# A change to a kernel

A Trainium2 kernel in Tile for eight cores. Each change is traced through the code before it is run; then its result is given, and at the end why.

## The inputs

From the reference program:

~~~python
kernel_name = 'mk_seq_postln_d1_jaxref_r4_d93ed7'
~~~

The reference program's inputs, by name, type and shape, before any split over the cores:

~~~text
L0_attn_x: bfloat16 [2, 2048, 256]
L0_attn_w_dw: bfloat16 [256, 3]
L0_attn_w_pw: bfloat16 [256, 256]
L0_attn_w_qkv: bfloat16 [768, 256]
L0_attn_w_o: bfloat16 [256, 256]
L0_attn_w_gate: bfloat16 [256, 256]
L0_attn_b_gate: bfloat16 [256]
L0_attn_ln_g: bfloat16 [256]
L0_attn_ln_b: bfloat16 [256]
L0_attn_w_moe_gate: bfloat16 [4, 256]
L0_attn_w1: bfloat16 [4, 1024, 256]
L0_attn_b1: bfloat16 [4, 1024]
L0_attn_w2: bfloat16 [4, 256, 1024]
L0_attn_b2: bfloat16 [4, 256]
L0_ffn_W_router: bfloat16 [256, 8]
L0_ffn_b_router: bfloat16 [8]
L0_ffn_W1: bfloat16 [8, 256, 1024]
L0_ffn_b1: bfloat16 [8, 1024]
L0_ffn_W2: bfloat16 [8, 1024, 256]
L0_ffn_b2: bfloat16 [8, 256]
~~~

## The kernel

This version passes the check below.

~~~python
import numpy as np
import ml_dtypes
import concourse.bass as bass
from concourse import mybir
from concourse.libnrt import PhysicalAddress, logical_to_physical_core_id
from concourse.kernels.custom_comms.operand import get_peer_info
BF = mybir.dt.bfloat16
F32 = mybir.dt.float32
I32 = mybir.dt.int32
U32 = mybir.dt.uint32
ACT = mybir.ActivationFunctionType
ALU = mybir.AluOpType
AX = mybir.AxisListType
ENGT = mybir.EngineType
NOSYNC = mybir.DependencyInfo(mybir.DependencyClass.NoSync, mybir.DependencyReason.DATA)
ALL8 = [list(range(8))]
NPBF = ml_dtypes.bfloat16
T = 512
NB = 4
D = 256
HB = 2
HT = 256
def input_shard_spec():
    return {
        "L0_attn_w1": (("core_a", "core_b"), "hbm", None),
        "L0_attn_w2": (("core_a", "core_b"), None, "hbm"),
    }
def _tables():
    inv = 1.0 / 10000.0 ** (np.arange(0, 16, 2, dtype=np.float64) / 16)
    pos = np.arange(2048, dtype=np.float64)
    th = pos[None, :] * inv[:, None]
    d = np.arange(128)
    i = (d % 16) // 2
    cos = np.cos(th)[i]
    sin = np.sin(th)[i]
    cs = np.zeros((4, 128, 2, T), np.float32)
    for r in range(4):
        cs[r, :, 0] = cos[:, r * T : (r + 1) * T]
        cs[r, :, 1] = sin[:, r * T : (r + 1) * T]
    bd = np.zeros((128, 8, 17), np.float32)
    for p in range(128):
        bd[p, p // 16] = 1.0
    bd = bd.reshape(128, 136)
    causal = (np.arange(128)[:, None] <= np.arange(128)[None, :]).astype(np.float32)
    ident = np.eye(128)
    z = np.zeros((128, 128))
    rot = np.zeros((128, 128))
    for q in range(64):
        rot[2 * q + 1, 2 * q] = -1.0
        rot[2 * q, 2 * q + 1] = 1.0
    id2 = np.concatenate([ident, rot], axis=1)
    con1 = np.concatenate(
        [np.tile(causal, (1, 4)), np.tile((causal - 1) * 1e30, (1, 4)), bd, bd], axis=1
    )
    con2 = np.concatenate(
        [
            z, ident, z,
            np.triu(np.ones((128, 128)), 1),
            np.ones((128, 128)),
            np.arange(1, 257)[None, :].repeat(128, 0),
            np.stack([np.arange(1, 129), np.zeros(128)], 1)[:, None, :].repeat(8, 1).reshape(128, 16),
            np.stack([np.arange(129, 257), np.zeros(128)], 1)[:, None, :].repeat(8, 1).reshape(128, 16),
        ],
        axis=1,
    )
    even = ((d // 16) % 2 == 0).astype(np.float32)
    conf = np.concatenate([ident, np.arange(8)[None, :].repeat(128, 0)], axis=1).astype(np.float32)
    pc = np.zeros((8, 128, 12), np.float32)
    for p in range(8):
        pc[p, :, 0] = 0.0 if p % 4 == 0 else 1.0
        pc[p, :, 1] = 1.0 - pc[p, :, 0]
        pc[p, :, 2] = even
        pc[p, :, 3] = 1 - even
        for r in range(8):
            pc[p, :, 4 + r] = 1.0 if (r // 4 == p // 4 and r < p) else 0.0
    return cs.astype(NPBF), id2.astype(NPBF), con1.astype(NPBF), con2.astype(NPBF), conf, pc
def _peer(arm, q):
    ph = logical_to_physical_core_id(arm.logical - arm.logical % 8 + q, arm.node_id_4)
    return PhysicalAddress.from_phys(ph, node_id=arm.node_id_4)
def _engines(src, dst):
    return bin(get_peer_info(src, dst).peer_dma_mask).count("1")
def kernel(tc, ins, outs):
    from contextlib import ExitStack
    with ExitStack() as es:
        _body(tc, ins, outs, es)
def _body(tc, ins, outs, es):
    nc = tc.nc
    V, S, G, PE = nc.vector, nc.scalar, nc.gpsimd, nc.tensor
    cs_np, id_np, con1_np, con2_np, conf_np, pc_np = _tables()
    cs_d = nc.inline_tensor(cs_np.reshape(4 * 128, 2 * T), name="cs_tab")
    id_d = nc.inline_tensor(id_np, name="id_tab")
    con1_d = nc.inline_tensor(con1_np, name="con1_tab")
    con2_d = nc.inline_tensor(con2_np, name="con2_tab")
    conf_d = nc.inline_tensor(conf_np, name="conf_tab")
    pc_d = nc.inline_tensor(pc_np.reshape(8 * 128, 12), name="pc_tab")
    cp = es.enter_context(tc.sbuf_pool(name="cp", bufs=1))
    wk = es.enter_context(tc.sbuf_pool(name="wk", bufs=2))
    ps = es.enter_context(tc.psum_pool(name="ps", bufs=1))
    def ct(shape, dt, name, tag=None):
        return cp.tile(shape, dt, name=name, tag=tag or name)
    def wt(shape, dt, name, tag=None, bufs=2):
        return wk.tile(shape, dt, name=name, tag=tag or name, bufs=bufs)
    def pmm(shape, dt=F32):
        return ps.tile(shape, dt, name="mm", tag="mm", bufs=3)
    turns = {"tr": 0, "acc": 0}
    def pone(name, i, shape, dt=F32):
        return ps.tile(shape, dt, name=name + str(i), tag=name + str(i), bufs=1)
    def ptr(shape, dt=BF):
        turns["tr"] ^= 1
        return pone("tr", turns["tr"], shape, dt)
    def pacc(shape, dt=F32):
        turns["acc"] ^= 1
        return pone("acc", turns["acc"], shape, dt)
    def pfa(shape, dt=F32):
        return ps.tile(shape, dt, name="fa", tag="fa", bufs=1)
    def behind(m, first):
        tc.add_manual_dep(m.ins, first.ins.name, NOSYNC, reason="first write of the bank")
    pid = nc.sync.partition_id()
    x = ins["L0_attn_x"].rearrange("b t d -> (b t) d")
    idt = ct([128, 256], BF, "idt")
    nc.scalar.dma_start(out=idt[:], in_=id_d[:, :])
    x_tok = ct([128, NB, D], BF, "x_tok")
    nc.sync.dma_start(out=x_tok[:], in_=x[bass.ds(pid * T, T), :].rearrange("(b p) d -> p b d", p=128))
    wpn = ct([128, 2, D], BF, "wpn")
    nc.scalar.dma_start(out=wpn[:], in_=ins["L0_attn_w_pw"].rearrange("(b p) d -> p b d", p=128))
    wdw = ct([128, 2, 3], BF, "wdw")
    nc.gpsimd.dma_start(out=wdw[:], in_=ins["L0_attn_w_dw"].rearrange("(k p) j -> p k j", p=128))
    x_h = ct([3, D], BF, "x_h")
    nc.sync.dma_start(out=x_h[:], in_=x[bass.ds((pid * T + 4093) % 4096, 3), :])
    wqn = ct([128, 6, D], BF, "wqn", "wqn")
    nc.scalar.dma_start(out=wqn[:], in_=ins["L0_attn_w_qkv"].rearrange("(b p) d -> p b d", p=128))
    pc = ct([128, 12], F32, "pc")
    nc.sync.dma_start(out=pc[:], in_=pc_d[bass.ds(pid * 128, 128), :])
    w1s = ct([128, 4, D], BF, "w1s")
    nc.sync.dma_start(out=w1s[:], in_=ins["L0_attn_w1"].rearrange("a (b p) d -> p (a b) d", p=128))
    cs = ct([128, 2, T], BF, "cs")
    nc.sync.dma_start(out=cs[:].rearrange("p a t -> p (a t)"), in_=cs_d[bass.ds((pid % 4) * 128, 128), :])
    w2s = ct([128, 2, 512], BF, "w2s")
    nc.sync.dma_start(out=w2s[:], in_=ins["L0_attn_w2"].rearrange("a (k p) f -> p (a k) f", p=128))
    con1 = ct([128, 1296], BF, "con1")
    nc.sync.dma_start(out=con1[:], in_=con1_d[:, :])
    won = ct([128, 2, D], BF, "won")
    nc.sync.dma_start(out=won[:], in_=ins["L0_attn_w_o"].rearrange("(b p) d -> p b d", p=128))
    wgn = ct([128, 2, D], BF, "wgn")
    nc.sync.dma_start(out=wgn[:], in_=ins["L0_attn_w_gate"].rearrange("(b p) d -> p b d", p=128))
    bg = ct([128, D], BF, "bg")
    G.memset(bg[:], 0.0)
    nc.sync.dma_start(out=bg[0:1, :], in_=ins["L0_attn_b_gate"].rearrange("(a d) -> a d", a=1))
    vr = ct([128, 128], BF, "vr")
    G.memset(vr[:], 0.0)
    nc.sync.dma_start(out=vr[112:114, :], in_=ins["L0_attn_ln_g"].rearrange("(f p) -> f p", p=128))
    nc.sync.dma_start(out=vr[114:116, :], in_=ins["L0_attn_ln_b"].rearrange("(f p) -> f p", p=128))
    nc.sync.dma_start(out=vr[0:32, :], in_=ins["L0_attn_b1"].rearrange("e (f p) -> (e f) p", p=128))
    nc.sync.dma_start(out=vr[32:96, :], in_=ins["L0_ffn_b1"].rearrange("e (f p) -> (e f) p", p=128))
    nc.sync.dma_start(out=vr[116:124, :], in_=ins["L0_attn_w_moe_gate"].rearrange("e (f p) -> (e f) p", p=128))
    b2a = ct([128, D], BF, "b2a")
    G.memset(b2a[:], 0.0)
    nc.sync.dma_start(out=b2a[0:4, :], in_=ins["L0_attn_b2"][:, :])
    b2f = ct([128, D], BF, "b2f")
    G.memset(b2f[:], 0.0)
    nc.sync.dma_start(out=b2f[0:8, :], in_=ins["L0_ffn_b2"][:, :])
    con2 = ct([128, 928], BF, "con2")
    nc.sync.dma_start(out=con2[:], in_=con2_d[:, :])
    conf = ct([128, 136], F32, "conf")
    nc.sync.dma_start(out=conf[:], in_=conf_d[:, :])
    wr_b = ct([128, 2, 8], BF, "wr_b")
    nc.sync.dma_start(out=wr_b[:], in_=ins["L0_ffn_W_router"].rearrange("(k p) e -> p k e", p=128))
    br_b = ct([128, 8], BF, "br_b")
    nc.sync.dma_start(out=br_b[:], in_=ins["L0_ffn_b_router"].rearrange("(a d) -> a d", a=1).to_broadcast([128, 8]))
    ident = idt[:, 0:128]
    rot = idt[:, 128:256]
    cmask = con1[:, 0:512]
    negm = con1[:, 512:1024]
    bd2 = con1[:, 1024:1296]
    ones_r0 = con1[:, 0:128]
    id0 = con2[:, 0:384]
    tri = con2[:, 384:512]
    ones128 = con2[:, 512:640]
    iota1 = con2[:, 640:896]
    tokc = con2[:, 896:928].rearrange("p (a e two) -> p a e two", a=2, two=2)
    identf = conf[:, 0:128]
    iota8 = conf[:, 128:136]
    hm0, hm1 = pc[:, 0:1], pc[:, 1:2]
    even, odd = pc[:, 2:3], pc[:, 3:4]
    rmask = pc[:, 4:12]
    zbf = ct([128, 512], BF, "zbf")
    V.memset(zbf[:], 0.0)
    nhalf = ct([128, 2], F32, "nhalf")
    V.memset(nhalf[:], -0.5)
    va = ct([128, NB, 16, 17], BF, "va")
    G.memset(va[:].rearrange("p b h m -> p (b h m)"), 1.0)
    wu = pfa([128, 512])
    for _ in range(10):
        PE.matmul(wu[:], zbf[:, 0:128], zbf[:], start=True, stop=True)
    wdf = ct([128, 2, 3], F32, "wdf")
    V.tensor_copy(wdf[:], wdw[:])
    wpd = ct([128, 3, 2, D], BF, "wpd")
    tp = ptr([128, 2, 2, 128])
    for k in range(2):
        for b in range(2):
            PE.transpose(tp[:, k, b, :], wpn[:, b, k * 128 : k * 128 + 128], ident)
    for k in range(2):
        for j in range(3):
            src = tp[:, k].rearrange("p b t -> p (b t)")
            if (k * 3 + j) % 2 == 0:
                V.tensor_scalar(wpd[:, j, k, :], src, wdf[:, k, j : j + 1], None, ALU.mult)
            else:
                S.activation(wpd[:, j, k, :], src, ACT.Copy, scale=wdf[:, k, j : j + 1])
    wqT = ct([128, 2, 768], BF, "wqT", "wqT")
    wrT = ct([128, 2, 512], BF, "wrT")
    def qkw(which):
        lo = which * 2
        for mat, dst, eng in ((ident, wqT, V.tensor_copy), (rot, wrT, S.copy)):
            if which == 2 and mat is rot:
                continue
            tp = ptr([128, 2, 2, 128], F32)
            for k in range(2):
                for b in range(2):
                    PE.matmul(tp[:, k, b, :], wqn[:, lo + b, k * 128 : k * 128 + 128], mat, start=True, stop=True)
            eng(dst[:, :, lo * 128 : lo * 128 + 256], tp[:].rearrange("p k b t -> p k (b t)"))
    xT = ct([128, 2, 515], BF, "xT", "xT")
    tp = ptr([128, 2, NB, 128])
    for k in range(2):
        for b in range(NB):
            PE.transpose(tp[:, k, b, :], x_tok[:, b, k * 128 : k * 128 + 128], ident)
    V.tensor_copy(xT[:, 0, 3:515], tp[:, 0].rearrange("p b t -> p (b t)"))
    S.copy(xT[:, 1, 3:515], tp[:, 1].rearrange("p b t -> p (b t)"))
    tp = ptr([128, 2, 4])
    for k in range(2):
        PE.transpose(tp[:, k, 0:3], x_h[0:3, k * 128 : k * 128 + 128], ident[0:3, 0:3])
    V.tensor_scalar(xT[:, :, 0:3], tp[:, :, 0:3], hm0, None, ALU.mult)
    qkw(1)
    x1T = ct([128, 2, 513], BF, "x1T")
    for c0, n in ((0, 257), (257, 256)):
        for m in range(2):
            p_ = pmm([128, 257])
            for k in range(2):
                for j in range(3):
                    PE.matmul(p_[:, 0:n], wpd[:, j, k, m * 128 : m * 128 + 128], xT[:, k, c0 + j : c0 + j + n], start=(k == 0 and j == 0), stop=False)
            PE.matmul(p_[:, 0:n], ident, xT[:, m, c0 + 2 : c0 + 2 + n], start=False, stop=True)
            (S.copy if m == 0 else V.tensor_copy)(x1T[:, m, c0 : c0 + n], p_[:, 0:n])
    h1c = wt([128, 2], F32, "h1c")
    V.tensor_scalar(h1c[:], x1T[:, :, 0], hm0, None, ALU.mult)
    V.scalar_tensor_tensor(x1T[:, :, 0], x1T[:, :, 1], hm1, h1c[:], ALU.mult, ALU.add)
    wsh = ct([128, 2, 1024], BF, "wsh")
    W8a = ct([128, 8, 1024], BF, "W8a")
    W8b = ct([128, 8, 1024], BF, "W8b")
    def share(i):
        tp = ptr([128, 1024])
        if i == 0:
            for k in range(2):
                for fb in range(4):
                    PE.transpose(tp[:, k * 512 + fb * 128 : k * 512 + fb * 128 + 128], w1s[:, fb, k * 128 : k * 128 + 128], ident)
        else:
            for fb in range(4):
                for k in range(2):
                    PE.transpose(tp[:, fb * 256 + k * 128 : fb * 256 + k * 128 + 128], w2s[:, k, fb * 128 : fb * 128 + 128], ident)
        V.tensor_copy(wsh[:, i, 0:512], tp[:, 0:512])
        S.copy(wsh[:, i, 512:1024], tp[:, 512:1024])
    def share_send(i):
        dst = (W8a, W8b)[i]
        with tc.collective(replica_groups=ALL8, shared_outs=[dst[:]], sems=1) as cc:
            inc = cc.remote_dma_broadcast_einops(dst[:], wsh[:, i, :], remote_sem=cc.sems[0], repeat="R p f -> S p R f")
            cc.wait_inc(cc.sems[0], inc, acquire=[dst[:]])
    share(0)
    share_send(0)
    qkw(2)
    qkw(0)
    share(1)
    qT = ct([128, 2, T], BF, "qT", "qT")
    kT = ct([128, 2, T], BF, "kT")
    kTm = ct([128, 2, 2, T], BF, "kTm", "kTm")
    def feat(which, dst):
        for c in range(2):
            off = which * 256 + c * 128
            p0 = pmm([128, T])
            for k in range(2):
                PE.matmul(p0[:], wqT[:, k, off : off + 128], x1T[:, k, 1:513], start=(k == 0), stop=(k == 1))
            p1 = pmm([128, T])
            for k in range(2):
                PE.matmul(p1[:], wrT[:, k, off : off + 128], x1T[:, k, 1:513], start=(k == 0), stop=(k == 1))
            t0 = wt([128, T], BF, "rp0", None, 4)
            V.tensor_tensor(t0[:], p0[:], cs[:, 0, :], ALU.mult)
            p1c = wt([128, T], BF, "rp1", None, 3)
            S.copy(p1c[:], p1[:])
            t1 = wt([128, T], BF, "rpt")
            V.tensor_tensor(t1[:], p1c[:], cs[:, 1, :], ALU.mult)
            z = wt([128, T], BF, "rpz")
            V.tensor_tensor(z[:], t0[:], t1[:], ALU.add)
            zm = wt([128, T], BF, "rpm")
            V.tensor_scalar(zm[:], z[:], 0.0, None, ALU.min)
            ez = wt([128, T], BF, "rpe")
            S.activation(ez[:], zm[:], ACT.Exp)
            zp = wt([128, T], BF, "rpp")
            S.activation(zp[:], z[:], ACT.Relu)
            V.tensor_tensor(dst[:, c, :], zp[:], ez[:], ALU.add)
    feat(1, kT)
    for b in range(NB):
        p_ = pacc([128, D])
        for k in range(2):
            PE.matmul(p_[:], x1T[:, k, 1 + b * 128 : 129 + b * 128], wqT[:, k, 512:768], start=(k == 0), stop=(k == 1))
        S.copy(va[:, b, :, 0:16], p_[:].rearrange("p (h m) -> p h m", m=16))
    kt = ct([128, NB, D], BF, "kt", "kt")
    tp = ptr([128, NB, 2, 128])
    for b in range(NB):
        for c in range(2):
            PE.transpose(tp[:, b, c, :], kT[:, c, b * 128 : b * 128 + 128], ident)
    V.tensor_copy(kt[:, 0:2].rearrange("p b d -> p (b d)"), tp[:, 0:2].rearrange("p b c t -> p (b c t)"))
    S.copy(kt[:, 2:4].rearrange("p b d -> p (b d)"), tp[:, 2:4].rearrange("p b c t -> p (b c t)"))
    def state(n):
        p_ = pacc([128, 2, 136])
        for c in range(2):
            for b in range(n):
                PE.matmul(p_[:, c, :], kt[:, b, c * 128 : c * 128 + 128], va[:, b, c * 8 : c * 8 + 8, :].rearrange("p h m -> p (h m)"), start=(b == 0), stop=(b == n - 1))
        return p_
    p_ = state(NB)
    stm = wt([128, 272], F32, "stm", bufs=1)
    V.tensor_tensor(stm[:], p_[:].rearrange("p c f -> p (c f)"), bd2, ALU.mult)
    snd = ct([128, 34], F32, "snd")
    V.tensor_reduce(snd[:].rearrange("p (c m) -> p c m", c=2), stm[:].rearrange("p (c h m) -> p c m h", c=2, m=17), AX.X, ALU.add)
    rcv = ct([128, 8, 34], F32, "rcv")
    with tc.collective(replica_groups=ALL8, shared_outs=[rcv[:]], sems=1) as cc:
        inc = cc.remote_dma_broadcast_einops(rcv[:], snd[:], remote_sem=cc.sems[0], repeat="R p f -> S p R f")
        cc.wait_inc(cc.sems[0], inc, acquire=[rcv[:]])
    share_send(1)
    feat(0, qT)
    for c in range(2):
        V.tensor_scalar(kTm[:, 0, c, :], kT[:, c, :], even, None, ALU.mult)
        V.tensor_scalar(kTm[:, 1, c, :], kT[:, c, :], odd, None, ALU.mult)
    sl = ct([128, 3, 272], BF, "sl", "wqn")
    for j in range(3):
        p_ = state(j + 1)
        V.tensor_tensor(sl[:, j, :], p_[:].rearrange("p c f -> p (c f)"), bd2, ALU.mult)
    woT = ct([128, 2, D], BF, "woT")
    wgT = ct([128, 2, D], BF, "wgT")
    for src, dst, sc in ((wgn, wgT, 1.0), (won, woT, 0.5)):
        tp = ptr([128, 2, 2, 128])
        for k in range(2):
            for b in range(2):
                PE.transpose(tp[:, k, b, :], src[:, b, k * 128 : k * 128 + 128], ident)
        S.activation(dst[:].rearrange("p k e -> p (k e)"), tp[:].rearrange("p k b t -> p (k b t)"), ACT.Copy, scale=sc)
    vc = ct([128, 128], F32, "vc")
    tp = ptr([128, 128])
    PE.transpose(tp[:], vr[:], ident)
    V.tensor_copy(vc[:], tp[:])
    wmg = ct([128, 2, 4], BF, "wmg")
    V.tensor_copy(wmg[:], tp[:, 116:124].rearrange("p (e k) -> p k e", k=2))
    wr = ct([128, 2, 8], F32, "wr")
    V.tensor_copy(wr[:], wr_b[:])
    br = ct([128, 8], F32, "br")
    V.tensor_copy(br[:], br_b[:])
    dT = ct([128, 2, T], BF, "dT", "w1s")
    G.tensor_tensor(dT[:], x1T[:, :, 1:513], x1T[:, :, 0:512], ALU.subtract)
    gate = ct([128, NB, D], BF, "gate", "w2s")
    for b in range(NB):
        p_ = pmm([128, D])
        for k in range(2):
            PE.matmul(p_[:], dT[:, k, b * 128 : b * 128 + 128], wgT[:, k, :], start=(k == 0), stop=False)
        PE.matmul(p_[:], ones_r0, bg[:], start=False, stop=True)
        S.activation(gate[:, b, :], p_[:], ACT.Tanh, scale=0.5)
    x2 = ct([128, NB, D], F32, "x2")
    hT = ct([128, 2, T], BF, "hT", "xT")
    gw = ct([128, NB, 4], F32, "gw")
    acc = ct([128, NB, D], F32, "acc")
    gwp = ct([128, NB, 128], BF, "gwp")
    G.memset(gwp[:].rearrange("p b e -> p (b e)"), 0.0)
    def rstd(mv, n):
        rs = wt([128, n], F32, "brs%d" % n)
        V.tensor_scalar(rs[:], mv, 1e-5, None, ALU.add)
        G.tensor_tensor(rs[:], rs[:], nhalf[:, 0:n], ALU.pow)
        return rs
    def stats(mv, src):
        st = wt([128, 6], F32, "bst")
        V.bn_stats(st[:], src)
        V.bn_aggr(mv, st[:])
    A = {}
    def blk(b):
        return slice(b * 128, b * 128 + 128)
    def scores(b):
        bs = blk(b)
        sT = wt([128, 4, 512], BF, "sT", "st4", 4)
        for i in range(4):
            p_ = pmm([128, 4, 128])
            soft = i % 2 == 1
            if soft:
                PE.matmul(p_[:].rearrange("p a t -> p (a t)"), ident, negm, start=True, stop=False, skip_group_check=True)
            for c in range(2):
                for j in range(2):
                    PE.matmul(p_[:, c * 2 + j, :], kTm[32 * i : 32 * i + 32, j, c, bs], qT[32 * i : 32 * i + 32, c, bs], start=not soft, stop=True, skip_group_check=True)
            if soft:
                S.activation(sT[:, i, :], p_[:].rearrange("p a t -> p (a t)"), ACT.Relu)
            else:
                V.tensor_tensor(sT[:, i, :], p_[:].rearrange("p a t -> p (a t)"), cmask, ALU.mult)
        A["sT", b] = sT
    for b in range(NB):
        scores(b)
    rw = wt([128, 8, 34], F32, "stm", bufs=1)
    V.tensor_tensor(rw[:], rcv[:], rmask.unsqueeze(2).to_broadcast([128, 8, 34]), ALU.mult)
    pre = wt([128, 34], F32, "pre")
    V.tensor_reduce(pre[:], rw[:].rearrange("p r m -> p m r"), AX.X, ALU.add)
    sp = ct([128, 272], BF, "sp")
    for c in range(2):
        V.tensor_tensor(
            sp[:, c * 136 : c * 136 + 136].rearrange("p (h m) -> p h m", m=17),
            bd2[:, 0:136].rearrange("p (h m) -> p h m", m=17),
            pre[:, c * 17 : c * 17 + 17].unsqueeze(1).to_broadcast([128, 8, 17]),
            ALU.mult,
        )
    w1f = ct([128, 16, 1024], BF, "w1f")
    w2f = ct([128, 64, D], BF, "w2f")
    V.tensor_copy(w1f[0:1, :, 0], W8b[0:1, 7, 0:16])
    V.tensor_copy(w2f[0:1, 0:64:8, 0], W8b[0:1, 6, 0:8])
    for e in range(8):
        nc.sync.dma_start(out=w1f[:, e * 2 : e * 2 + 2, :], in_=ins["L0_ffn_W1"][e].rearrange("(k p) f -> p k f", p=128))
        nc.sync.dma_start(out=w2f[:, e * 8 : e * 8 + 8, :], in_=ins["L0_ffn_W2"][e].rearrange("(b p) d -> p b d", p=128))
    def values(b):
        bs = blk(b)
        sT = A["sT", b]
        av = (pacc if b % 2 == 0 else pfa)([128, 272])
        first = PE.matmul(av[:], ident, zbf[:, 0:272], start=True, stop=False, skip_group_check=True)
        if b > 0:
            for c in range(2):
                PE.matmul(av[:, c * 136 : c * 136 + 136], qT[:, c, bs], sl[:, b - 1, c * 136 : c * 136 + 136], start=False, stop=False, skip_group_check=True)
        for i in range(4):
            for c in range(2):
                for j in range(2):
                    h = c * 8 + i * 2 + j
                    PE.matmul(av[:, h * 17 : h * 17 + 17], sT[:, i, (c * 2 + j) * 128 : (c * 2 + j) * 128 + 128], va[:, b, h, :], start=False, stop=False, skip_group_check=True)
        for c in range(2):
            PE.matmul(av[:, c * 136 : c * 136 + 136], qT[:, c, bs], sp[:, c * 136 : c * 136 + 136], start=False, stop=(c == 1), skip_group_check=True)
        avv = av[:].rearrange("p (h m) -> p h m", m=17)
        rd = wt([128, 16], F32, "rd")
        V.tensor_scalar(rd[:], avv[:, :, 16], 1e-6, None, ALU.add)
        V.reciprocal(rd[:], rd[:])
        at = wt([128, 16, 16], BF, "at")
        V.tensor_tensor(at[:], avv[:, :, 0:16], rd[:].unsqueeze(2).to_broadcast([128, 16, 16]), ALU.mult)
        A["at", b] = at
    def output(b):
        at = A["at", b]
        tp = ptr([128, 2, 128])
        for k in range(2):
            PE.transpose(tp[:, k, :], at[:].rearrange("p h m -> p (h m)")[:, k * 128 : k * 128 + 128], ident)
        aT = wt([128, 2, 128], BF, "aT")
        S.copy(aT[:], tp[:])
        po = pmm([128, 2, D])
        for k in range(2):
            PE.matmul(po[:, 0, :], aT[:, k, :], woT[:, k, :], start=(k == 0), stop=(k == 1), skip_group_check=True)
        for k in range(2):
            PE.matmul(po[:, 1, k * 128 : k * 128 + 128], x1T[:, k, 1 + b * 128 : 129 + b * 128], ident, start=True, stop=True, skip_group_check=True)
        go = wt([128, D], F32, "go", "rpz")
        V.scalar_tensor_tensor(go[:], gate[:, b, :], 1.0, po[:, 0, :], ALU.add, ALU.mult)
        V.tensor_tensor(x2[:, b, :], go[:], po[:, 1, :], ALU.add)
        if b % 2 == 0:
            A["mv", b // 2] = wt([128, 2, 2], F32, "bmv")
        stats(A["mv", b // 2][:, b % 2, :], x2[:, b, :])
    def hidden(hf):
        mv = A["mv", hf]
        rs = rstd(mv[:, :, 1], 2)
        nb = wt([128, 2], F32, "nb")
        V.scalar_tensor_tensor(nb[:], mv[:, :, 0], -1.0, rs[:], ALU.mult, ALU.mult)
        for i in range(2):
            b = hf * HB + i
            bs = blk(b)
            xh = wt([128, D], BF, "xh")
            if i == 0:
                S.activation(xh[:], x2[:, b, :], ACT.Identity, bias=nb[:, i : i + 1], scale=rs[:, i : i + 1])
            else:
                V.tensor_scalar(xh[:], x2[:, b, :], rs[:, i : i + 1], nb[:, i : i + 1], ALU.mult, ALU.add)
            tp = ptr([128, 2, 128])
            for k in range(2):
                PE.transpose(tp[:, k, :], xh[:, k * 128 : k * 128 + 128], ident)
            V.tensor_scalar(hT[:, 0, bs], tp[:, 0, :], vc[:, 112:113], vc[:, 114:115], ALU.mult, ALU.add)
            S.activation(hT[:, 1, bs], tp[:, 1, :], ACT.Identity, bias=vc[:, 115:116], scale=vc[:, 113:114])
    def gating(hf):
        b0 = hf * HB
        bb = slice(b0, b0 + 2)
        lp = ptr([128, 2, 4], F32)
        for i in range(2):
            for k in range(2):
                PE.matmul(lp[:, i, :], hT[:, k, (b0 + i) * 128 : (b0 + i) * 128 + 128], wmg[:, k, :], start=(k == 0), stop=(k == 1))
        mx = wt([128, 2], F32, "mx")
        V.tensor_reduce(mx[:], lp[:], AX.X, ALU.max)
        lg = wt([128, 2, 4], F32, "lg")
        V.tensor_tensor(lg[:], lp[:], mx[:].unsqueeze(2).to_broadcast([128, 2, 4]), ALU.subtract)
        th = wt([128, 2, 4], F32, "th")
        S.activation(th[:], lg[:], ACT.Tanh, scale=0.5)
        de = wt([128, 2, 4], F32, "de")
        V.tensor_scalar(de[:], th[:], -1.0, 1.0, ALU.mult, ALU.add)
        V.reciprocal(de[:], de[:])
        ex = wt([128, 2, 4], F32, "ex")
        V.scalar_tensor_tensor(ex[:], th[:], 1.0, de[:], ALU.add, ALU.mult)
        sm = wt([128, 2], F32, "sm")
        V.tensor_reduce(sm[:], ex[:], AX.X, ALU.add)
        V.reciprocal(sm[:], sm[:])
        V.tensor_tensor(gw[:, bb, :], ex[:], sm[:].unsqueeze(2).to_broadcast([128, 2, 4]), ALU.mult)
        V.tensor_copy(gwp[:, bb, 0:4], gw[:, bb, :])
        tp = ptr([128, 2, 128])
        for i in range(2):
            PE.transpose(tp[:, i, :], gwp[:, b0 + i, :], ident)
        gT = wt([128, 2, 128], BF, "gT")
        S.copy(gT[:], tp[:])
        p_ = pmm([128, 2, D])
        for i in range(2):
            PE.matmul(p_[:, i, :], gT[:, i, :], b2a[:], start=True, stop=False)
            PE.matmul(p_[:, i, :], ident, x_tok[:, b0 + i, :], start=False, stop=True)
        for i in range(2):
            V.tensor_tensor(acc[:, b0 + i, :], p_[:, i, :], x2[:, b0 + i, :], ALU.add)
    H = {}
    def moe_up(m, c):
        hf, e = divmod(m, 4)
        t0 = hf * HT
        if c == 0:
            H[m] = wt([128, 8, HT], BF, "hid", "st4", 4)
        hid = H[m]
        p_ = pmm([128, 2, HT])
        for u in range(2):
            fb = c * 2 + u
            R, fi = 2 * e + fb // 4, fb % 4
            for k in range(2):
                PE.matmul(p_[:, u, :], W8a[:, R, k * 512 + fi * 128 : k * 512 + fi * 128 + 128], hT[:, k, t0 : t0 + HT], start=(k == 0), stop=(k == 1))
        for u in range(2):
            fb = c * 2 + u
            S.activation(hid[:, fb, :], p_[:, u, :], ACT.Silu, bias=vc[:, e * 8 + fb : e * 8 + fb + 1])
    def moe_down(m, c):
        hf, e = divmod(m, 4)
        if c == 0:
            H["y", m] = pacc([128, 2, D])
        hid, y = H[m], H["y", m]
        i = c // 2
        b = hf * HB + i
        for fb in range(c % 2 * 4, c % 2 * 4 + 4):
            R, fi = 2 * e + fb // 4, fb % 4
            PE.matmul(y[:, i, :], hid[:, fb, i * 128 : i * 128 + 128], W8b[:, R, fi * 256 : fi * 256 + 256], start=(fb == 0), stop=(fb == 7))
        if c == 3 and m < 7:
            for i in range(2):
                moe_acc(m, i)
    def moe_acc(m, i):
        hf, e = divmod(m, 4)
        b = hf * HB + i
        V.scalar_tensor_tensor(acc[:, b, :], H["y", m][:, i, :], gw[:, b, e : e + 1], acc[:, b, :], ALU.mult, ALU.add)
    x3 = ct([128, NB, D], F32, "x3", "kTm")
    x3b = ct([128, NB, D], BF, "x3b", "qT")
    wgt = ct([128, NB, 8], F32, "wgt")
    mine = ct([128, NB, D], BF, "mine", "kt")
    ENG = {"P": (PE, ENGT.PE), "A": (S, ENGT.Activation), "V": (V, ENGT.DVE)}
    yTs = ct([128, 3, 2, HT], BF, "yTs", "wqT")
    G.memset(yTs[:].rearrange("p i a b -> p (i a b)"), 0.0)
    TW = ct([128, 2, 2, 8, 2], BF, "TW")
    for hf in range(2):
        G.tensor_copy(TW[:, hf], tokc)
    regs = {}
    for key, (eng, _) in ENG.items():
        one = eng.alloc_register("one" + key)
        eng.reg_mov(one, 1)
        two = eng.alloc_register("two" + key)
        eng.reg_mov(two, 2)
        st = eng.alloc_register("st" + key)
        eng.reg_mov(st, 256 if key == "A" else 128)
        regs[key] = (one, two, st)
    def hold(n):
        for _ in range(n):
            yield
    def normed(hf, dst, lag):
        b0 = hf * HB
        mv = wt([128, 2, 2], F32, "bmv2")
        for i in range(2):
            stats(mv[:, i, :], acc[:, b0 + i, :])
            yield
        rs = rstd(mv[:, :, 1], 2)
        yield from hold(3 + 2 * lag)
        for i in range(2):
            V.tensor_scalar(dst[:, b0 + i, :], acc[:, b0 + i, :], mv[:, i, 0:1], rs[:, i : i + 1], ALU.subtract, ALU.mult)
            yield
    def route(hf, q, bank):
        b0 = hf * HB
        lag = hf
        if hf == 1:
            for i in range(2):
                moe_acc(7, i)
                yield
        yield from normed(hf, x3, lag)
        m8 = wt([128, 2, 8], F32, "m8")
        i8 = wt([128, 2, 8], U32, "i8")
        yield from hold(lag)
        tpf = bank([128, 2, 2, 128], F32)
        for i in range(2):
            b = b0 + i
            G.tensor_copy(x3b[:, b, :], x3[:, b, :])
            for k in range(2):
                PE.transpose(tpf[:, i, k, :], x3[:, b, k * 128 : k * 128 + 128], identf)
        yield from hold(1 + lag)
        x3Tf = wt([128, 2, 2, 128], F32, "x3Tf", "rpt")
        S.copy(x3Tf[:].rearrange("p a b c -> p (a b c)"), tpf[:].rearrange("p a b c -> p (a b c)"))
        yield
        yield
        lp = bank([128, 2, 8], F32)
        for i in range(2):
            for k in range(2):
                PE.matmul(lp[:, i, :], x3Tf[:, i, k, :], wr[:, k, :], start=(k == 0), stop=(k == 1))
        yield from hold(1 + 2 * lag)
        lo = wt([128, 2, 8], F32, "lo")
        V.tensor_tensor(lo[:], lp[:], br[:].unsqueeze(1).to_broadcast([128, 2, 8]), ALU.add)
        for i in range(2):
            V.max(m8[:, i, :], lo[:, i, :])
        yield
        df = wt([128, 2], F32, "df")
        V.tensor_tensor(df[:], m8[:, :, 1], m8[:, :, 0], ALU.subtract)
        for i in range(2):
            V.max_index(i8[:, i, :], m8[:, i, :], lo[:, i, :])
        i8f = wt([128, 2, 2], F32, "i8f")
        V.tensor_copy(i8f[:], i8[:, :, 0:2])
        yield
        tt = wt([128, 2], F32, "tt")
        S.activation(tt[:], df[:], ACT.Tanh, scale=0.5)
        yield from hold(1 + lag)
        ww = wt([128, 2, 2], F32, "ww")
        V.tensor_scalar(ww[:, :, 1], tt[:], 0.5, 0.5, ALU.mult, ALU.add)
        V.tensor_scalar(ww[:, :, 0], tt[:], -0.5, 0.5, ALU.mult, ALU.add)
        yield
        wa = wt([128, 2, 2, 8], F32, "wa")
        for j in range(2):
            for i in range(2):
                V.tensor_scalar(wa[:, j, i, :], iota8, i8f[:, i, j : j + 1], ww[:, i, j : j + 1], ALU.is_equal, ALU.mult)
            yield
        V.tensor_tensor(wgt[:, b0 : b0 + 2, :], wa[:, 0], wa[:, 1], ALU.add)
        M = wt([128, 2, 8], BF, "M")
        V.tensor_scalar(M[:], wgt[:, b0 : b0 + 2, :], 0.0, None, ALU.is_gt)
        V.tensor_copy(TW[:, hf, :, :, 1], wgt[:, b0 : b0 + 2, :])
        V.tensor_copy(gwp[:, b0 : b0 + 2, 0:8], wgt[:, b0 : b0 + 2, :])
        yield
        yield
        cr = bank([128, 3, 8], F32)
        first = PE.matmul(cr[:, 0:2, :].rearrange("p a e -> p (a e)"), tri, M[:].rearrange("p a e -> p (a e)"), start=True, stop=False, skip_group_check=True)
        behind(PE.matmul(cr[:, 1, :], ones128, M[:, 0, :], start=False, stop=False, skip_group_check=True), first)
        for i in range(2):
            behind(PE.matmul(cr[:, 2, :], ones128, M[:, i, :], start=False, stop=(i == 1), skip_group_check=True), first)
        yield from hold(1 + lag)
        cnt = wt([1, 16], I32, "cnt")
        V.tensor_scalar(cnt[:, 0:8], cr[0:1, 2, :], 1.0, None, ALU.max)
        ov = wt([1, 8], F32, "ov")
        V.tensor_scalar(ov[:], cr[0:1, 2, :], 128.0, 127.0, ALU.is_gt, ALU.mult)
        V.tensor_scalar(cnt[:, 8:16], ov[:], 1.0, None, ALU.add)
        r1 = wt([128, 2, 8], F32, "r1")
        V.scalar_tensor_tensor(r1[:], cr[:, 0:2, :], 1.0, M[:], ALU.add, ALU.mult)
        q["r1"] = r1
        wtp = bank([128, 2, 128], BF)
        for i in range(2):
            PE.transpose(wtp[:, i, :], gwp[:, b0 + i, :], ident)
        yield
        q["wT"] = wt([128, 2, 128], BF, "wT", "gT")
        S.copy(q["wT"][:], wtp[:])
        yield
        sh = {}
        q.update(sh=sh, hf=hf)
        for key in "VAP":
            eng, et = ENG[key]
            one, two, st = regs[key]
            _, v = nc.values_load_multi_w_load_instructions(cnt[0:1, 0:16], engines=(et,), min_val=1, max_val=256, skip_runtime_bounds_check_because="counts of 256 tokens, at least one")
            r0 = hf * 16
            for g in range(0, 8, 4):
                eng.move_shape([eng.shape_register(r0 + g + i) for i in range(4)], [[(one, v[g + i]), (one, one), (one, one), (one, one)] for i in range(4)])
                w = v[0:8] if key == "A" else v[8:16]
                eng.move_shape([eng.shape_register(r0 + 8 + g + i) for i in range(4)], [[(one, w[g + i]), (st, two), (one, one), (one, one)] for i in range(4)])
            yield
            sh[key] = [(eng.shape_register(r0 + e), eng.shape_register(r0 + 8 + e)) for e in range(8)]
    def onehot(i, half=None):
        q, e = Q[i // 8], i % 8
        if half != 1:
            q["P", e] = wt([128, 2, HT], BF, "P", "rp0", 4)
        P = q["P", e]
        for tb in (0, 1) if half is None else (half,):
            V.tensor_scalar(P[:, tb, :], iota1, q["r1"][:, tb, e : e + 1], None, ALU.is_equal)
    def gather_x(i):
        q, e = Q[i // 8], i % 8
        n1 = q["sh"]["P"][e][0]
        b0, P = q["hf"] * HB, q["P", e]
        xp = pone("tr", 0, [128, 2, HT])
        for k in range(2):
            for tb in range(2):
                PE.matmul(xp[:, k, :].shape_from_register(n1), x3b[:, b0 + tb, k * 128 : k * 128 + 128], P[:, tb, :].shape_from_register(n1), start=(tb == 0), stop=(tb == 1))
        xe = wt([128, 2, HT], BF, "xe", "rp1", 3)
        n2 = q["sh"]["A"][e][1]
        S.activation(xe[:].shape_from_register(n2), xp[:].shape_from_register(n2), ACT.Copy)
        q["xe", e] = xe
    def gather_t(i):
        q, e = Q[i // 8], i % 8
        P = q["P", e]
        twp = pone("tr" if i == 0 else "acc", 1, [128, 2, 2])
        for sb in range(2):
            for tb in range(2):
                PE.matmul(twp[:, sb, :], P[:, tb, sb * 128 : sb * 128 + 128], TW[:, q["hf"], tb, e, :], start=(tb == 0), stop=(tb == 1))
        q["tw", e] = twp
    def slots(i):
        q, e = Q[i // 8], i % 8
        tw = wt([128, 2, 2], F32, "tw", None, 3)
        S.copy(tw[:], q["tw", e][:])
        q["tw", e] = tw
    def scatter(i):
        q, e = Q[i // 8], i % 8
        tw = q["tw", e]
        PT = wt([128, HT], BF, "PT", None, 4)
        V.tensor_scalar(PT[:], iota1, tw[:, 0, 0:1], tw[:, 0, 1:2], ALU.is_equal, ALU.mult)
        PT2 = wt([128, HT], BF, "PT2", None, 4)
        G.tensor_scalar(PT2[:], iota1, tw[:, 1, 0:1], tw[:, 1, 1:2], ALU.is_equal, ALU.mult)
        q["PT", e] = (PT, PT2)
    def up(i, c):
        on_act = (0, 2, 3) if 1 <= i <= 3 else (0, 2)
        q, e = Q[i // 8], i % 8
        sh = q["sh"]
        xe = q["xe", e]
        n1 = {k: sh[k][e][0] for k in sh}
        if c == 0:
            q["hid", e] = wt([128, 8, HT], BF, "hid", "st4", 4)
        hid = q["hid", e]
        p_ = pmm([128, 2, HT])
        for u in range(2):
            fb = c * 2 + u
            for k in range(2):
                PE.matmul(p_[:, u, :].shape_from_register(n1["P"]), w1f[:, e * 2 + k, fb * 128 : fb * 128 + 128], xe[:, k, :].shape_from_register(n1["P"]), start=(k == 0), stop=(k == 1))
        for u in range(2):
            fb = c * 2 + u
            bias = vc[:, 32 + e * 8 + fb : 33 + e * 8 + fb]
            if c in on_act:
                S.activation(hid[:, fb, :].shape_from_register(n1["A"]), p_[:, u, :].shape_from_register(n1["A"]), ACT.Relu, bias=bias)
            else:
                V.tensor_scalar(hid[:, fb, :].shape_from_register(n1["V"]), p_[:, u, :].shape_from_register(n1["V"]), bias, 0.0, ALU.add, ALU.max)
    def down(i, c):
        q, e = Q[i // 8], i % 8
        sh = q["sh"]
        hid = q["hid", e]
        n1 = {k: sh[k][e][0] for k in sh}
        yT = yTs[:, e % 3]
        if c == 0:
            q["yp", e] = pone("acc", 0, [128, 2, HT])
        yp = q["yp", e]
        k = c // 2
        for fb in range(c % 2 * 4, c % 2 * 4 + 4):
            PE.matmul(yp[:, k, :].shape_from_register(n1["P"]), w2f[:, e * 8 + fb, k * 128 : k * 128 + 128], hid[:, fb, :].shape_from_register(n1["P"]), start=(fb == 0), stop=(fb == 7))
        if c == 3:
            n2 = sh["A"][e][1]
            S.activation(yT.shape_from_register(n2), yp[:].shape_from_register(n2), ACT.Copy)
    def turn(i):
        q, e = Q[i // 8], i % 8
        n2 = q["sh"]["P"][e][1]
        yT = yTs[:, e % 3]
        ys = pone("tr", 1, [128, 2, 2, 128])
        for k in range(2):
            PE.matmul(ys[:, 0, k, :], yT[:, k, 0:128], ident, start=True, stop=True)
        for k in range(2):
            PE.matmul(ys[:, 1].shape_from_register(n2), yT[:, k, 128:256], id0[:, 128 - 128 * k : 384 - 128 * k].rearrange("p (a s) -> p a s", a=2).shape_from_register(n2), start=(k == 0), stop=(k == 1))
        q["ys", e] = ys
    def turned(i):
        q, e = Q[i // 8], i % 8
        n2 = q["sh"]["V"][e][1]
        ys = q["ys", e]
        yb = wt([128, 2, 2, 128], BF, "yb", "rpm", 2)
        S.copy(yb[:, 0], ys[:, 0])
        V.tensor_copy(yb[:, 1].shape_from_register(n2), ys[:, 1].shape_from_register(n2))
        q["yb", e] = yb
    def comb(i):
        q, e = Q[i // 8], i % 8
        n2 = q["sh"]["P"][e][1]
        PT, PT2 = q["PT", e]
        yb = q["yb", e]
        if e == 0:
            q["fa"] = pfa([128, 2, D])
            first = PE.matmul(q["fa"][:, 0, :], q["wT"][:, 0, :], b2f[:], start=True, stop=False, skip_group_check=True)
            behind(PE.matmul(q["fa"][:, 1, :], q["wT"][:, 1, :], b2f[:], start=False, stop=False, skip_group_check=True), first)
        fa = q["fa"]
        for tb in range(2):
            PE.matmul(fa[:, tb, :], PT[:, tb * 128 : tb * 128 + 128], yb[:, 0].rearrange("p a s -> p (a s)"), start=False, stop=False, skip_group_check=True)
            PE.matmul(fa[:, tb, :].rearrange("p (a s) -> p a s", a=2).shape_from_register(n2), PT2[:, tb * 128 : tb * 128 + 128], yb[:, 1].shape_from_register(n2), start=False, stop=(e == 7), skip_group_check=True)
    allo = W8a[:].rearrange("p r (b d) -> p r b d", b=NB)
    orow = outs[0].rearrange("b (r c p) d -> p (b r) c d", r=4, c=NB, p=128)
    def finish(q):
        hf, fa = q["hf"], q["fa"]
        b0 = hf * HB
        for tb in range(2):
            V.tensor_tensor(acc[:, b0 + tb, :], fa[:, tb, :], x3[:, b0 + tb, :], ALU.add)
            yield
        yield from normed(hf, mine, 1)
    def deliver(hf):
        b0 = hf * HB
        bb = slice(b0, b0 + 2)
        G.tensor_copy(allo[:, 0, bb], mine[:, bb])
        with tc.collective(replica_groups=ALL8, shared_outs=[allo[:, :, bb]], sems=1, alternate_barrier_sems=(hf == 1)) as cc:
            for arm in tc.SwitchCoreId([ENGT.Pool], n=256):
                r = arm.logical % 8
                if r != 0:
                    me = get_peer_info(arm.pa, _peer(arm, 0))
                    cc.remote_dma(allo[:, r, bb], mine[:, bb], remote_sem=cc.sems[0], pid=me.peer_pid, routing_id=me.peer_routing_id, dma_engine_mask=me.peer_dma_mask)
                else:
                    cc.wait_entry_barrier(synchronizes=[allo[:, :, bb]])
                    cc.wait_inc(cc.sems[0], sum(_engines(_peer(arm, q_), arm.pa) for q_ in range(1, 8)), acquire=[allo[:, :, bb]])
        for c in range(b0, b0 + 2):
            nc.sync.dma_start(out=orow[:, :, c, :], in_=allo[:, :, c])
    values(0)
    values(1)
    output(0)
    output(1)
    values(2)
    hidden(0)
    values(3)
    output(2)
    output(3)
    gating(0)
    hidden(1)
    gating(1)
    Q = {0: {}, 1: {}}
    side = []
    def slot(n=1):
        for _ in range(n):
            if side and next(side[0], side) is side:
                side.pop(0)
    def drain():
        while side:
            slot()
    def at(f, i, *a):
        if 0 <= i < 16:
            f(i, *a)
    with tc.manual_schedule(engines={ENGT.PE, ENGT.Activation, ENGT.DVE}):
        turns["acc"] = 1
        for m in range(-1, 8):
            if m == 4:
                side.append(route(0, Q[0], ptr))
            for c in range(4):
                if m + 1 < 8:
                    moe_up(m + 1, c)
                    slot()
                if m == 6 and c == 3:
                    drain()
                    onehot(0)
                if m == 7:
                    if c == 0:
                        gather_x(0)
                        onehot(1)
                    else:
                        up(0, c - 1)
                    if c == 2:
                        gather_t(0)
                        gather_x(1)
                if m >= 0:
                    moe_down(m, c)
                slot()
        up(0, 3)
        slots(0)
        onehot(2)
        side.append(route(1, Q[1], pmm))
        for i in range(0, 17):
            for c in range(4):
                at(down, i, c)
                if i < 6:
                    slot()
                at(up, i + 1, c)
                if c == 0:
                    at(scatter, i)
                if c < 2:
                    if i not in (5, 6):
                        at(onehot, i + 3, c)
                    if i == 6:
                        onehot(8 + c)
                if c == 1:
                    at(turn, i - 1)
                elif c == 2:
                    at(turned, i - 1)
                slot()
            at(gather_x, i + 2)
            at(gather_t, i + 1)
            at(comb, i - 1)
            at(slots, i + 1)
            if i == 8:
                side.append(finish(Q[0]))
        side.append(finish(Q[1]))
        drain()
    deliver(0)
    deliver(1)
~~~

## The check

Each version is built for the chip and then run in the instruction-level simulator with its race detector on. The run must end, and the outputs must be finite and agree with the reference within bounds. A version can fail by a data race, a semaphore race, a deadlock, NaN or inf, wrong values, a read of memory that it has not written, or a refusal by the build. The simulator fills memory that was never written with NaN and refuses most reads of bytes that still belong to an earlier tile. Tile gives a tile its slot at its first write; tiles of one tag take their slots in the order in which the code first writes them, while other ready work may be reordered; a deadlock over slots is found when the kernel is built.

## Change 1, to the kernel above

~~~diff
--- before.py
+++ after.py
@@ -567,7 +567,7 @@
             stats(mv[:, i, :], acc[:, b0 + i, :])
             yield
         rs = rstd(mv[:, :, 1], 2)
-        yield from hold(3 + 2 * lag)
+        yield from hold(3 + 4 * lag)
         for i in range(2):
             V.tensor_scalar(dst[:, b0 + i, :], acc[:, b0 + i, :], mv[:, i, 0:1], rs[:, i : i + 1], ALU.subtract, ALU.mult)
             yield
@@ -581,14 +581,14 @@
         yield from normed(hf, x3, lag)
         m8 = wt([128, 2, 8], F32, "m8")
         i8 = wt([128, 2, 8], U32, "i8")
-        yield from hold(lag)
+        yield from hold(3 * lag)
         tpf = bank([128, 2, 2, 128], F32)
         for i in range(2):
             b = b0 + i
             G.tensor_copy(x3b[:, b, :], x3[:, b, :])
             for k in range(2):
                 PE.transpose(tpf[:, i, k, :], x3[:, b, k * 128 : k * 128 + 128], identf)
-        yield from hold(1 + lag)
+        yield from hold(1 + 2 * lag)
         x3Tf = wt([128, 2, 2, 128], F32, "x3Tf", "rpt")
         S.copy(x3Tf[:].rearrange("p a b c -> p (a b c)"), tpf[:].rearrange("p a b c -> p (a b c)"))
         yield
@@ -704,7 +704,7 @@
         G.tensor_scalar(PT2[:], iota1, tw[:, 1, 0:1], tw[:, 1, 1:2], ALU.is_equal, ALU.mult)
         q["PT", e] = (PT, PT2)
     def up(i, c):
-        on_act = (0, 2, 3) if 1 <= i <= 3 else (0, 2)
+        on_act = (0, 1, 2, 3) if 1 <= i <= 3 else (0, 1)
         q, e = Q[i // 8], i % 8
         sh = q["sh"]
         xe = q["xe", e]
@@ -846,14 +846,17 @@
         slots(0)
         onehot(2)
         side.append(route(1, Q[1], pmm))
-        for i in range(0, 17):
+        for i in range(0, 18):
             for c in range(4):
                 at(down, i, c)
                 if i < 6:
                     slot()
                 at(up, i + 1, c)
                 if c == 0:
+                    at(comb, i - 2)
                     at(scatter, i)
+                    if i == 9:
+                        side.append(finish(Q[0]))
                 if c < 2:
                     if i not in (5, 6):
                         at(onehot, i + 3, c)
@@ -861,15 +864,11 @@
                         onehot(8 + c)
                 if c == 1:
                     at(turn, i - 1)
-                elif c == 2:
                     at(turned, i - 1)
                 slot()
             at(gather_x, i + 2)
             at(gather_t, i + 1)
-            at(comb, i - 1)
             at(slots, i + 1)
-            if i == 8:
-                side.append(finish(Q[0]))
         side.append(finish(Q[1]))
         drain()
     deliver(0)
~~~

### Trace

1. The hunks, in order.
- `normed`: `hold(3 + 2 * lag)` becomes `hold(3 + 4 * lag)`. Only the trip count before the scaling writes of `x3` or `mine` changes.
- `route`: `hold(lag)` becomes `hold(3 * lag)` before `tpf`, and `hold(1 + lag)` becomes `hold(1 + 2 * lag)` between the `tpf` transposes and `S.copy(x3Tf...)`. For half 1 the bank is `pmm`, tag "mm", 3 slots.
- `up`: `on_act` becomes all four chunks for i = 1..3 and (0, 1) otherwise. It touches `hid` and "mm".
- Main loop: 18 trips. `comb(i-1)` at the end of a trip becomes `comb(i-2)` in c == 0 after `up(i+1, 0)` (fa, PT, PT2, yb). `finish(Q[0])` is appended at i == 9, c == 0.
- `turned(i-1)` moves from c == 2 to c == 1, right after `turn` (tr1, yb). The old `comb` and `finish` lines go.

2. Does route(1) still end before its results are needed? With lag = 1 the yields now are: 2 (`moe_acc`), 2 (stats), 7, 2 (scaling), 3, 3, 2, 3, 1, 1, 2, 1, 2, 2, 2, 1, 1, 3, a sum of 40, against 35 before. The generator ends on call 41.
Trips 0 to 5 give two slots per c, 8 per trip and 48 in all. Calls 1..40 fill trips 0..4, and call 41 is the first slot of trip 5. `q["r1"]` is set on call 36, in trip 4. Its first use is `onehot(8 + c)` in trip 6, and `sh` is first used by `gather_x(8)` at the end of trip 6. No missing key arises. Route(0) has lag 0, so all its holds keep their counts.

3. Can the longer life of `tpf` close a cycle over the three "mm" slots? PE, ACT and DVE keep written order. If tpf is tile n, a third `up` allocated before its `S.copy` would be tile n+3. Its matmul would need a free slot, while its ACT evacuation would sit ahead of that `S.copy`.
`hold(3)` puts the copy three slot calls later. If tpf is written in the slot before `up`, the sequence is up, slot, down, slot, up, slot: two `up` tiles, n+1 and n+2. If it is written in the slot after `up`, the sequence is down, slot, up, slot, next c's down, slot: one `up` tile. Either way n+3 is first written after the copy in program order, so a wait for tpf's release would be met.

4. The added holds total 5, which is odd, so later route steps change parity. `lp` keeps hold 3 until `V.tensor_tensor(lo...)`, giving at most two `up` tiles by the same count. `cr` has hold 2: one `up` tile from either parity. All its readers (`cnt`, `ov`, `r1`) run in one call before `wtp` is allocated. `wtp` is copied one call later, with at most one `up` tile between. No later phase reaches n+3.

5. `on_act`: does any chunk lose its writer? Each c takes exactly one branch, so all eight `hid` rows are written for the `n1` columns that `down` later reads. ACT uses `n1["A"]`, DVE uses `n1["V"]`; both come from the same `cnt[0:1, 0:16]` entries. ACT computes func(scale*in + bias) per the Trainium skill's ScalarE page, so Relu with a bias column equals the DVE add followed by max. `p_` in PSUM is readable by both engines, and Tile orders both readers. For i = 1..3 DVE simply drops out of `p_`.

6. `turned(i-1)` directly after `turn(i-1)`: is anything read early? The trip i order is down(i,1), up(i+1,1), onehot(i+3,1), turn, turned. `turn` reads `yTs[:, e % 3]`, written by ACT in down(i-1, 3) of trip i-1. `tr1` was last read by turned(i-2) in trip i-1, and `gather_t(0)`, the last user of tr1 before the loop, was evacuated by `slots(0)` before the loop. PE stands ahead of both copies and waits only on older work. ACT and DVE both read the `ys` bank; the PSUM page counts even read against read on one bank and quadrant as a collision, but Tile serializes two engines on one bank of a tensor.

7. `yb` has 2 slots and now lives longer. yb(i-1) is written in trip i, c = 1, and read by comb(i-1) in trip i+1, c = 0. yb(i+1) needs that slot in trip i+2, c = 1. Trip 2: comb(0) in c = 0, then yb(1) in c = 1. Trip 3: comb(1), then yb(2) takes the slot of yb(0), freed in trip 2. There is no cycle.

8. PT and PT2, 4 slots: scatter(i) in trip i needs the release of PT(i-4), last read by comb(i-4) in trip i-2. This closes with two trips in hand. `tw`, 3 slots: slots(i+1) replaces tw(i-2), last read by scatter(i-2). `twp` in acc1 is still evacuated by `slots` in the trip that writes it. `yTs[e % 3]` is untouched by `comb`.

9. The single `fa` bank: is comb(8)'s `start=True` placed after the reads of half 0? comb(7) runs in trip 9, c = 0. `finish(Q[0])` is appended right after it, and `side` is empty since trip 5. Trip 9 has one slot per c: c = 0 emits the tb = 0 read, c = 1 the tb = 1 read. comb(8) writes the new `fa` in trip 10, c = 0, after both on the written order, so its slot wait is met by earlier DVE work. Within a half, the first matmul of e == 0 clears the bank and all others use `start=False`; the move does not change that order, and the `behind` edge stays.

10. The tail. i = 16: down, up and scatter are out of range; turn(15) and turned(15) run at c = 1; comb(14) ran at c = 0. i = 17: comb(15) runs at c = 0, and turn(16) is rejected by `0 <= i < 16`. `finish(Q[1])` follows, so `fa` holds all eight experts. With range 17 comb(15) would have been lost; range 18 supplies it.

11. `finish(Q[0])` now has 2 + 2 + 7 + 2 = 13 yields, so call 14 ends it in trip 12. It shares "bmv2" and "brs2", each with 2 slots, and no other `normed` runs beside it. `deliver` is unchanged and depends on `mine`, which is written before the manual block ends.

12. No new tile, tag, shape or semaphore appears, so the space and the semaphores stand. The riskiest new access is the `tpf` read after a longer hold under three "mm" slots; at most two `up` tiles fit before `S.copy(x3Tf...)`. Next is the fa hand-over, closed by the two finish reads in trip 9 ahead of comb(8) in trip 10. The forecast is a pass; what remains is an unseen ordering interaction with the Pool queue, which is scheduled freely.

Verdict before the run: it passes the check (chance of passing: 90 in 100).

### Result

The version passed the check.

## Why change 1 passed

A near version deadlocked:

~~~text
concourse.bass_interp.DeadlockException: Deadlock detected!
Tile fa_2553 (needed by I-2554, InstMatmult from kernel.py::767) is waiting for a slot of tag 'fa' (without tag= or offset=, a tile's tag is its name) of pool 'ps' (bufs=1); all of that tag's slots are held by fa_1750.
If the tiles on a line above must be live at the same time, raise bufs= for their tag or give some of them another tag.
Core 0, ins I-2555, InstMatmult from kernel.py::768 deadlocked waiting for instruction I-2554, InstMatmult from kernel.py::767 to start in instruction I-2555
[cut]
~~~

From that version to this one:

~~~diff
--- before.py
+++ after.py
@@ -856,4 +856,6 @@
                     at(comb, i - 2)
                     at(scatter, i)
+                    if i == 9:
+                        side.append(finish(Q[0]))
                 if c < 2:
                     if i not in (5, 6):
@@ -868,6 +870,4 @@
             at(gather_t, i + 1)
             at(slots, i + 1)
-            if i == 9:
-                side.append(finish(Q[0]))
         side.append(finish(Q[1]))
         drain()
~~~

The likeliest break was the single `fa` slot (`bufs=1`). After the change `comb(8)`, which asks for a new `fa`, runs in trip 10 at c == 0 through `at(comb, i - 2)`. The old `fa` is last read by the two `V.tensor_tensor(acc[:, b0 + tb, :], fa[:, tb, :], ...)` adds in `finish(Q[0])`, one per `slot()`. Here both adds are written before that `comb`.

The line that keeps this is `if i == 9: side.append(finish(Q[0]))`, placed in c == 0 right after `at(comb, i - 2)`, so after `comb(7)`. `side` is empty by then, and for i >= 6 each c has one slot: c = 0 writes the first add, c = 1 the second. Both stand a trip ahead of `comb(8)`.

The near version appended the generator at the end of trip 9. Its first slot then came at the end of c == 0 in trip 10, behind `comb(8)`. The message fits: `fa_2553` waits for a slot held by `fa_1750`. The deciding rule comes from the code and the message: under `tc.manual_schedule` DVE and PE keep written order, so a freeing read must not be written behind DVE work that waits for PE work placed after the next tile's first write; writing both reads before that first write is the safe order. By the code, `turned(9)` in trip 10, c == 1, closes the cycle: its DVE copy waits for `turn(9)`, which stands behind `comb(8)` on PE, and the second add is written behind that copy. The printed part of the message does not name it.

On a chip. No chip run of this version is shown, and a pass in the simulator leaves that open.

The trace in hindsight. Step 9 decided it: it placed both `finish` reads in trip 9, c = 0 and 1, ahead of `comb(8)` in trip 10. The recounts hold: 40 yields and 41 calls for `route(1)` against 35 yields before, and 13 yields with call 14 in trip 12 for `finish(Q[0])`.

Step 11 is loose on a pair but right: nothing else runs `normed` beside it, since `side` emptied in trip 5. Step 12 misranks: "The riskiest new access is the `tpf` read after a longer hold", whereas the near run shows the `fa` hand-over as the place that breaks. The pass settles the doubts about the "mm" slots in steps 3 and 4 for the build, and about the Pool queue in step 12 for the simulator. No step rested on left-out lines.

To carry over. When a manually scheduled loop moves the last use of a one-slot PSUM tile, count the calls that emit its final reads and check that all are written before the next tile of that tag is first written.
